# A change to a kernel

A Trainium2 kernel in raw Bass. Each change is traced through the code before it is run; then its result is given, and at the end why.

## The inputs

The reference program's inputs, by name, type and shape:

~~~text
x: float32 [6250, 256]
src: int32 [200000]
dst: int32 [200000]
edge_attr_3: float32 [200000, 3]
L0_gnn_W: float32 [256, 256]
L0_gnn_a_src: float32 [8, 32]
L0_gnn_a_dst: float32 [8, 32]
L0_gnn_edge_W: float32 [256, 3]
L0_gnn_edge_b: float32 [256]
L0_gnn_bias: float32 [256]
L0_mix_Wq: float32 [256, 256]
L0_mix_bq: float32 [256]
L0_mix_Wk: float32 [256, 256]
L0_mix_bk: float32 [256]
L0_mix_Wv: float32 [256, 256]
L0_mix_bv: float32 [256]
L0_mix_Wo: float32 [256, 256]
L0_mix_bo: float32 [256]
L0_mix_W1: float32 [256, 1024]
L0_mix_b1: float32 [1024]
L0_mix_W2: float32 [1024, 256]
L0_mix_b2: float32 [256]
L0_mix_ln1_g: float32 [256]
L0_mix_ln1_b: float32 [256]
L0_mix_ln2_g: float32 [256]
L0_mix_ln2_b: float32 [256]
L0_ffn_W1: float32 [256, 1024]
L0_ffn_b1: float32 [1024]
L0_ffn_Wg: float32 [1024, 8]
L0_ffn_bg: float32 [8]
L0_ffn_Wd: float32 [8, 1024, 256]
L0_ffn_bd: float32 [8, 256]
~~~

## The kernel

This version passes the check below. Parts that the changes do not touch are left out, as marked.

~~~python
from contextlib import ExitStack
import concourse.bass as bass
from concourse import mybir
F32 = mybir.dt.float32
BF16 = mybir.dt.bfloat16
I32 = mybir.dt.int32
I16 = mybir.dt.int16
ALU = mybir.AluOpType
ACT = mybir.ActivationFunctionType
X = mybir.AxisListType.X
ds = bass.ds
N, C, H, D, FF, NE = 6250, 256, 8, 32, 1024, 8
E = 200000
P = 125
T = N // P
SB = T // 2
W2T = 2 * P
KC = C // 128
JF = FF // 128
SE = 512
NS_USED = -(-E // SE)
NCH = 1568
NS = NCH // 4
EP = NCH * 128
ITEMS = NS_USED + T - 1
G = 4
NG = ITEMS // G
assert NG * G == ITEMS
ITP = 456
EB = 4
JE = ITEMS // EB
assert JE * EB == ITEMS
HR = 8 + H * (D + 1)
HO = H * (D + 1)
NM = 3
CLEARS = 11
# ... lines 37 to 42 stand in the diff
HT = 8
NHP = 3
FB3 = [1, 2, 5, 6]
GBC = 28
NT2 = (N + NE * 127) // 128
SROW = C + 4
XROW = SROW + 1
# ... lines 50 to 56 left out
def wait(eng, sem, value):
    if isinstance(value, int) and value <= 0:
        return
    eng.wait_ge(sem, value)
def pipelined(eng, n, stages):
    top = max(lag for lag, _ in stages)
# ... lines 63 to 72 left out
def unrolled(n, stages):
    top = max(lag for lag, _ in stages)
    for s in range(n + top):
# ... lines 76 to 78 left out
def build_program(nc, io):
    stack = ExitStack()
    with stack:
        def sem(name):
            return stack.enter_context(nc.semaphore(name))
        def sems(name, n=2):
            return [sem(f"{name}{i}") for i in range(n)]
        def sb(name, shape, dt=F32, at=stack):
            return at.enter_context(nc.sbuf_tensor(name, shape, dt))
        bank = [stack.enter_context(nc.psum_tensor(f"bank{i}", [128, 512], F32)) for i in range(8)]
        h_tab = nc.dram_tensor("h_tab", (N, HR), F32).ap()
        hsplit = nc.dram_tensor("hsplit", (T, P, 3 * C), BF16).ap()
        attrx = nc.dram_tensor("attrx", (24, EP), BF16).ap()
        dst16 = nc.dram_tensor("dst16", (EP,), I16).ap()
        pen_d = nc.dram_tensor("pen_d", (EP,), F32).ap()
        links = nc.dram_tensor("links", (NS, 4, H, 4), F32).ap()
        accd = nc.dram_tensor("accd", (N, C), F32).ap()
# ... lines 96 to 103 stand in the diff
        ones_s = sb("ones_s", [1, 64])
        e_row = sb("e_row", [1, 64], I32)
# ... lines 106 to 122 stand in the diff
        items_ready, edges_stored, routed_filled, fill_ready = sem("items_ready"), sem("edges_stored"), sem("routed_filled"), sem("fill_ready")
        setup_mm, setup_ev = sem("setup_mm"), sem("setup_ev")
        mem_ab = ExitStack()
        xt = sb("xt", [P, T, C], at=mem_ab)
        mem_a = ExitStack()
        early = gbuf[:, :, :].rearrange("p c w -> p (c w)")
        hs = [early[0:P, 2 * HR * u:2 * HR * (u + 1)].rearrange("p (t c) -> p t c", t=2) for u in range(NHP)]
# ... lines 130 to 138 left out
        mem_a.close()
        mem_b = ExitStack()
# ... lines 141 to 147 left out
        b1m = sb("b1m", [128, JF], at=mem_b)
        mem_a2 = ExitStack()
        late = gbuf[:, 16:GBC, :].rearrange("p c w -> p (c w)")
        wkv = late[:, 0:KC * 2 * C].rearrange("p (k c) -> p k c", k=KC)
        bkv = late[0:P, 1024:1024 + 2 * C]
        kvb = [late[0:P, 1536 + 514 * u:1536 + 514 * (u + 1)] for u in range(2)]
# ... lines 154 to 159 stand in the diff
        zrow = late[0:1, 3076:3208]
        dlast_i = items[0:1, 0:NS]
        dlast = items[0:1, ITP:ITP + NS].bitcast(F32)
        mem_a2.close()
        bs = al[:, 9300:12544]
        eq, rq, qphi = (bs[:, 500 * n:500 * (n + 1)].rearrange("p (k n) -> p k n", k=KC) for n in range(3))
        atT = bs[:, 1500:2000].rearrange("p (u k n) -> p u k n", u=2, k=KC)
        at = [bs[0:P, 2000 + C * u:2000 + C * (u + 1)] for u in range(2)]
# ... lines 168 to 180 left out
        w2m = r1[:, KC * FF:KC * FF + JF * C].rearrange("p (j c) -> p j c", j=JF)
        f1 = r1[:, 4096:4096 + JF * W2T].rearrange("p (j n) -> p j n", j=JF)
        ynT = r1[:, 6400:6400 + KC * W2T].rearrange("p (k n) -> p k n", k=KC)
        mem_b.close()
        mem_ab.close()
        xnT = r1[:, 0:KC * N].rearrange("p (k n) -> p k n", k=KC)
        mem_e = ExitStack()
        dstb = [sb(f"dstb{b}", [P, SE], I16, mem_e) for b in range(EB)]
        att = [sb(f"att{b}", [56, SE], BF16, mem_e) for b in range(EB)]
        hbt = sb("hbt", [P, HT, 3, C], BF16, mem_e)
        oneh_t = [sb(f"oneh_t{q}", [P, SE], BF16, mem_e) for q in range(2)]
        enc = [sb(f"enc{q}", [128, KC, SE], at=mem_e) for q in range(2)]
        prod = [sb(f"prod{q}", [128, KC, SE], at=mem_e) for q in range(2)]
# ... lines 194 to 200 stand in the diff
        dtile = [sb(f"dtile{q}", [128, 4], at=mem_e) for q in range(NDT)]
        dist = [sb(f"dist{q}", [128, 4, P], at=mem_e) for q in range(2)]
        oneh = [sb(f"oneh{q}", [128, 4, P], at=mem_e) for q in range(NM)]
        msg = [sb(f"msg{q}", [128, 4, HO], at=mem_e) for q in range(NM - 1)] + [al[:, spare + 1666:spare + 1666 + 4 * HO].rearrange("p (c w) -> p c w", c=4)]
        link = [sb(f"link{q}", [33, 2, H, 17], at=mem_e) for q in range(2)]
        edge = sb("edge", [33, H, 17], at=mem_e)
        tot = sb("tot", [33, H, 17], at=mem_e)
        fin = [sb(f"fin{q}", [33, 128], at=mem_e) for q in range(2)]
        carry = sb("carry", [128, 2], at=mem_e)
        xs, exr = [small[0], al[:, spare + 1280:spare + 1408]], small[3]
        smax2 = al[:, spare + 1152:spare + 1280]
        fmax, smax = al[:, spare + 128:spare + 256], al[:, spare + 288:spare + 416]
        ends = [al[:, spare + 255 + a:spare + 288 + a] for a in range(2)]
        ex4 = small[4:6]
        top = sb("top", [1, H], at=mem_e)
        dl = sb("dl", [1, 2, H], at=mem_e)
        fac = sb("fac", [P, H], at=mem_e)
# ... lines 218 to 257 stand in the diff
        h_mm, hs_copied, h_stored, hb_stored = sem("h_mm"), sem("hs_copied"), sems("h_stored", NHP), sems("hb_stored", NHP)
        hb1_ready, pool_step, hb_ready, kv_mm = sem("hb1_ready"), sem("pool_step"), sem("hb_ready"), sem("kv_mm")
        kv_added, k_exped, kphi_ready, kv_acc = sem("kv_added"), sem("k_exped"), sem("kphi_ready"), sem("kv_acc")
# ... lines 261 to 266 stand in the diff
        n_ready, den_step, at_ready = sem("n_ready"), sem("den_step"), sem("at_ready")
        t_ready, atT_ready, o_ready, y1_read, y1_ready = sem("t_ready"), sem("atT_ready"), sem("o_ready"), sem("y1_read"), sem("y1_ready")
        ln1_var, ln1_sd, ln_step, yn_ready = sem("ln1_var"), sem("ln1_sd"), sem("ln_step"), sem("yn_ready")
        st_ready = sem("st_ready")
        yT_done, ynT_ready, f_mm, f_relu, g_ready = sem("yT_done"), sem("ynT_ready"), sem("f_mm"), sem("f_relu"), sem("g_ready")
        z_read, ln2_var, ln2_sd, ln2_step = sem("z_read"), sem("ln2_var"), sem("ln2_sd"), sem("ln2_step")
        st2_ready = sem("st2_ready")
        xr_in, acc_ready, acc_stored = sem("xr_in"), sem("acc_ready"), sem("acc_stored")
        item_in, oneh_t_ready, stepped, enc_ready = sems("item_in", EB), sem("oneh_t_ready"), sem("stepped"), sem("enc_ready")
        prod_ready, zeroed = sem("prod_ready"), sem("zeroed")
        links_in, pen_in = sems("links_in"), sems("pen_in")
        x_kept, x_local, ends_read, links_made, carry_read, x_dif, x_exp, ex_kept = (
            sem("x_kept"), sem("x_local"), sem("ends_read"), sem("links_made"), sem("carry_read"), sem("x_dif"), sem("x_exp"), sem("ex_kept"))
        dl_ready, fac_ready, acc_scaled = sem("dl_ready"), sem("fac_ready"), sem("acc_scaled")
        dt_ready, msg_ready, oneh_ready, dist_ready, acc_added = sem("dt_ready"), sem("msg_ready"), sem("oneh_ready"), sem("dist_ready"), sem("acc_added")
        xa_in, x2_step, rstd_ready, pack_ready = sem("xa_in"), sem("x2_step"), sem("rstd_ready"), sem("pack_ready")
        wr_in, routec_in, wd_in, xd_ready, xdt_done, xdT_ready, dh_mm, dh_gelu, lg_mm, lgs_ready, lg_sum, lg_ready = sem("wr_in"), sem("routec_in"), sem("wd_in"), sem("xd_ready"), sem("xdt_done"), sem("xdT_ready"), sem("dh_mm"), sem("dh_gelu"), sem("lg_mm"), sem("lgs_ready"), sem("lg_sum"), sem("lg_ready")
        r_step, r_exp, r_mm, route_ready = sem("r_step"), sem("r_exp"), sem("r_mm"), sem("route_ready")
        sidx_ready, scattered = sem("sidx_ready"), sems("scattered", SK)
        xg_in, xgn_ready, xo_ready, gT_done, gT_ready, gh_mm, gh_gelu, y_ready = sems("xg_in"), sem("xgn_ready"), sem("xo_ready"), sem("gT_done"), sem("gT_ready"), sem("gh_mm"), sem("gh_gelu"), sem("y_ready")
        og_ready, oidx_ready, out_stored = sem("og_ready"), sem("oidx_ready"), sems("out_stored")
        x_t = io["x"].rearrange("(p t) c -> p t c", p=P)
        h_tab_t = h_tab.rearrange("(p t) c -> p t c", p=P)
        hsplit_t = hsplit.rearrange("t p c -> (t p) c").rearrange("(p t) c -> p t c", p=P)
# ... lines 291 to 299 stand in the diff
            with eng.Fori(1, n - 1) as j:
                body(j)
# ... lines 302 to 304 left out
        attr_f = al[:, 784:784 + 4704].rearrange("p (k j) -> p k j", k=3)
        attr_b = [al[:, 5488 + 2352 * n:5488 + 2352 * (n + 1)].bitcast(BF16).rearrange("p (k j) -> p k j", k=3) for n in range(3)]
        EJ = EP // 128
        dst_n = al[:, 5488 + 2 * 2352:5488 + 2 * 2352 + EJ].bitcast(I32)
        TC = T // XC
        pair_i = al[:, 0:2 * EJ].bitcast(I32).rearrange("p (a j) -> p a j", a=2)
        pen_s = al[:, 2 * EJ:3 * EJ]
        NP = NS // 4
        ends_i = al[0:NP, 4704:4768].bitcast(I32).rearrange("p (k j) -> p k j", k=4)
        eqs = al[0:NP, 4768:4816].rearrange("p (k j) -> p k j", k=3)
        tabs = al[0:NP, 4816:4880].rearrange("p (k j) -> p k j", k=4)
        tabx = al[0:NP, 4880:4880 + 16 * 4 * H].rearrange("p (s k h c) -> p s k h c", s=4, k=4, h=H)
# ... lines 317 to 319 left out
        def _(sp):
# ... lines 321 to 328 left out
            sp.dma_start(dst_f[:, :].bitcast(I32), io["dst_t"]).then_inc(dst_in, 16)
# ... lines 330 to 332 left out
                sp.wait_ge(hs_copied, 2 * i + 2)
                sp.dma_start(h_tab_t[:, 2 * i:2 * i + 2, :], hs[i % NHP][:, :, :]).then_inc(h_stored[i % NHP], 16)
# ... lines 335 to 346 stand in the diff
                    for a in range(2):
                        at0 = 1 + 4 * i if a == 0 else 13 - 4 * i
                        sp.dma_start(link[g % 2][32 * a:32 * a + 1, :, :, at0:at0 + 4], links[ds(s[i], 1), 2 * a:2 * a + 2]).then_inc(links_in[g % 2], 16)
            def load_pen(g, s):
                wait(sp, x_dif, g - 1)
                for i in range(G):
                    for c in range(4):
                        row = 32 * c + H * i
                        sp.dma_start(pen[g % 2][row:row + H, 1:128], pen_d[ds(s[i] * SE + 128 * c + 1, 127)].partition_broadcast(H)).then_inc(pen_in[g % 2], 16)
            sp.wait_ge(fill_ready, 2)
            sp.dma_start(routed.rearrange("(t p) c -> p t c", p=128),
                         fill[:, :].unsqueeze(1).to_broadcast([128, NT2, SROW])).then_inc(routed_filled, 16)
# ... lines 359 to 364 stand in the diff
            sp.wait_ge(tables_made, 1)
            sp.dma_start(pen_d.rearrange("(p j) -> p j", p=128), pen_s).then_inc(tables_stored, 16)
            sp.wait_ge(tables_made, 2)
            sp.dma_start(links.rearrange("(p s) k h c -> p s k h c", s=4), tabx).then_inc(tables_stored, 16)
            sp.wait_ge(tables_stored, 32)
            sp.wait_ge(zeroed, CLEARS)
# ... lines 371 to 378 stand in the diff
            sp.dma_start(wgt[:, :, :], io["wgate"]).then_inc(wr_in, 16)
            sp.dma_start(lsum[:, :], io["lsum"]).then_inc(wr_in, 16)
            sp.dma_start(bg[:, :], io["bg"]).then_inc(wr_in, 16)
            sp.dma_start(b1f[:, :], io["b1f"]).then_inc(wr_in, 16)
            sp.wait_ge(stepped, STEPS)
            def x2_load(i):
                wait(sp, x2_step, 8 * i - 4)
                sp.dma_start(xa[:, :, :], accd_t[:, ds(2 * i, 2), :]).then_inc(xa_in, 16)
# ... lines 387 to 389 left out
            def x_load(j):
                for u in range(2):
                    wait(sp, xo_ready, 2 * j + u - 1)
                    sp.dma_start(xg[u][:, :], routed[ds((2 * j + u) * 128, 128), :]).then_inc(xg_in[u], 16)
# ... lines 394 to 397 left out
        def _(pool):
# ... lines 399 to 407 left out
            pool.memset(fill[:, SROW - 1:SROW], float(PAD_NODE)).then_inc(fill_ready, 1)
# ... lines 409 to 418 left out
                    pool.dma_start(hsplit_t[:, 2 * i:2 * i + 2, :], hb[i % NHP].rearrange("p t a c -> p t (a c)")).then_inc(hb_stored[i % NHP], 16)
            for p in range(NHP):
# ... lines 421 to 440 stand in the diff
                cleared[0] += 1
                pool.wait_ge(zeroed, cleared[0])
# ... lines 443 to 446 left out
            clear(tot[:, :, 16:17], -BIG)
            for q in range(2):
# ... lines 449 to 460 stand in the diff
                pool.tensor_tensor(mvr[:, :, 1], mvr[:, :, 1], eps_c[0:P, 0:1].to_broadcast([P, 2]), ALU.add).then_inc(rstd_ready, 1)
                pool.wait_ge(rstd_ready, 2 * i + 1)
                pool.tensor_tensor(mvr[:, :, 1], mvr[:, :, 1], half_c[0:P, 0:1].to_broadcast([P, 2]), ALU.pow).then_inc(rstd_ready, 1)
# ... lines 464 to 466 left out
            pool.tensor_copy(sidx[:, :], x2[:, :, SROW]).then_inc(sidx_ready, 1)
            pool.wait_ge(sidx_ready, 1)
            for t in range(T):
                pool.indirect_dma_start(routed, bass.IndirectOffsetOnAxis(ap=sidx[:, t:t + 1], axis=0), x2[:, t, 0:SROW], None).then_inc(scattered[t % SK], 16)
            def x_store(j):
                for u in range(2):
                    pool.wait_ge(xo_ready, 2 * j + u + 1)
                    wait(pool, out_stored[u], 16 * j)
                    pool.sem_inc(went_on, 1)
                    pool.tensor_copy(oidx[u][:, :], xo[u][:, SROW - 1:SROW]).then_inc(oidx_ready, 1)
                for u in range(2):
                    pool.wait_ge(og_ready, 2 * j + u + 1)
                    pool.wait_ge(oidx_ready, 2 * j + u + 1)
                    pool.sem_inc(went_on, 1)
                    pool.indirect_dma_start(io["out"], bass.IndirectOffsetOnAxis(ap=oidx[u][:, 0:1], axis=0), og[u][:, :], None,
# ... lines 482 to 484 left out
        def _(act):
# ... lines 486 to 491 left out
            def a_xnT(t):
                act.wait_ge(xT_done, t + 1)
                act.activation(xnT[:, :, t * P:(t + 1) * P], bank[t % 2][:, 0:KC * P].rearrange("p (k n) -> p k n", k=KC), ACT.Copy).then_inc(xnT_ready, 1)
            def a_h(t):
# ... lines 496 to 504 left out
                act.activation(hb[p][:, u, 0, :].rearrange("p (k h d) -> p h k d", k=KC, h=H), hn.rearrange("p h (k d) -> p h k d", k=KC), ACT.Copy).then_inc(hs_copied, 1)
# ... lines 506 to 513 left out
            def attr_part(n):
                wait(act, edges_ready, n + 1 if n else 0)
                act.activation(attr_b[n], attr_f, ACT.Copy).then_inc(attr_cast, 1)
# ... lines 517 to 534 left out
            act.dma_start(thr[:, :], io["thr"]).then_inc(consts_in, 16)
            act.dma_start(iota_i[:, :], io["iota_items"].partition_broadcast(64)).then_inc(consts_in, 16)
            act.dma_start(dlast_i, io["dst_last"]).then_inc(consts_in, 16)
            for t in range(T):
                a_exp(t)
                if t == 5:
                    act.wait_ge(edges_ready, 1)
                    act.dma_start(dst16.rearrange("(p j) -> p j", p=128), dst_s).then_inc(edges_stored, 16)
# ... lines 543 to 559 left out
            act.wait_ge(items_ready, 1)
# ... lines 561 to 568 left out
            def b_atT(i):
                act.wait_ge(t_ready, i + 1)
                wait(act, o_ready, i)
                act.activation(atT[:, :, :, :].rearrange("p u k n -> p (u k n)"), bank[3][:, 0:4 * P], ACT.Copy).then_inc(atT_ready, 1)
# ... lines 573 to 580 left out
            def f_ynT(i):
                act.wait_ge(yT_done, i + 1)
                wait(act, f_mm, JF * i)
                act.activation(ynT.rearrange("p k n -> p (k n)"), bank[0][:, 0:KC * W2T], ACT.Copy).then_inc(ynT_ready, 1)
# ... lines 585 to 588 left out
            def f_relu_(i):
                for j in range(JF):
                    act.wait_ge(f_mm, JF * i + j + 1)
                    wait(act, g_ready, JF * (i - 1) + j + 1)
                    act.activation(f1[:, j, :], bank[FB3[j % 4]][:, 0:W2T], ACT.Relu, bias=b1m[:, j:j + 1]).then_inc(f_relu, 1)
            def f_load_x(i):
                wait(act, acc_ready, 2 * i)
                act.dma_start(xr[:, :, :], x_t[:, ds(2 * i, 2), :]).then_inc(xr_in, 16)
            def f_store(i):
                act.wait_ge(acc_ready, 2 * i + 2)
                act.dma_start(acc_t[:, ds(2 * i, 2), :], ac[:, :, :]).then_inc(acc_stored, 16)
# ... lines 600 to 602 left out
            act.wait_ge(items_ready, 1)
            act.wait_ge(zeroed, CLEARS)
            def load_item(b, s):
                act.dma_start(dstb[b][:, :], dst16[ds(s * SE, SE)].partition_broadcast(P)).then_inc(item_in[b], 16)
                for a in range(KC):
                    act.dma_start(att[b][32 * a:32 * a + 24, :], attrx[:, ds(s * SE, SE)]).then_inc(item_in[b], 16)
            def load_tile(t):
                act.dma_start(hbt[:, ds(t & (HT - 1), 1), :, :].rearrange("p t a c -> p (t a c)"), hsplit[ds(t, 1)].rearrange("t p c -> p (t c)")).then_inc(node_in, 16)
# ... lines 611 to 613 left out
                    load_tile(t)
            def e_relu(n):
                wait(act, prod_ready, n - 1)
# ... lines 617 to 626 stand in the diff
            def m_oneh(n):
                q = n % 2
                act.wait_ge(dt_ready, n + 1)
# ... lines 630 to 634 left out
                act.activation(oneh[n % NM][:, :, :], dist[q][:, :, :], ACT.Relu, bias=1.0, scale=-1.0).then_inc(oneh_ready, 1)
            def g_x(g):
                wait(act, x_dif, g - 1)
                act.activation(xs[g % 2], bank[7][:, 0:128], ACT.Copy).then_inc(x_kept, 1)
# ... lines 639 to 641 left out
            def g_keep(g):
                act.wait_ge(ends_read, min(g + 2, NG))
                wait(act, msg_ready, G * (g - 1))
                wait(act, dl_ready, g)
                act.activation(top[:, :], bank[7][0:1, B1:B1 + H], ACT.Copy)
                act.activation(ex4[g % 2][:, :], bank[7][:, A1:A1 + 128], ACT.Copy).then_inc(ex_kept, 1)
            def g_fac(g):
                act.wait_ge(carry_read, min(g + 2, NG))
                wait(act, acc_scaled, g)
                act.activation(fac[:, :], bank[7][0:P, B2:B2 + H], ACT.Exp).then_inc(fac_ready, 1)
            def group_at(k, lag):
                return (k - lag) // G if k >= lag and (k - lag) % G == 0 and (k - lag) // G < NG else None
# ... lines 654 to 657 left out
            s0, t0 = item_regs(act, 0, 0, EB), item_regs(act, 1, 0, EB)
            for b in range(EB):
                load_item(b, s0[b])
# ... lines 661 to 666 stand in the diff
                if (g := group_at(k, 6)) is not None:
                    g_x(g)
                if k < ITEMS:
                    e_relu(k)
                if (g := group_at(k, 13)) is not None:
                    g_keep(g)
# ... lines 673 to 679 stand in the diff
                    m_oneh(k - 13)
                if 0 < k < ITEMS - EB + 1:
# ... lines 682 to 687 stand in the diff
                    s_dt, t_dt = item_regs(act, 0, k - 11), item_regs(act, 1, k - 11)
                if (g := group_at(k, 11)) is not None:
                    g_exp(g)
            act.wait_ge(stepped, STEPS)
            act.wait_ge(acc_added, ITEMS)
            act.dma_start(routec[:, :], io["routec"]).then_inc(routec_in, 16)
            act.dma_start(bdr, io["bd"].rearrange("o c -> (o c)").partition_broadcast(128)).then_inc(wd_in, 16)
            act.dma_start(wd[:, :, :], io["wd"]).then_inc(wd_in, 16)
            act.wait_ge(wr_in, 16 * 5)
            def d_xT(i):
                act.wait_ge(xdt_done, i + 1)
                wait(act, dh_mm, JF * i)
                act.activation(xdT[:, :, 0:W2T], bank[0][:, 0:KC * W2T].rearrange("p (k n) -> p k n", k=KC), ACT.Copy).then_inc(xdT_ready, 1)
            def d_gelu(i):
                wait(act, lg_mm, i)
                for j in range(JF):
                    act.wait_ge(dh_mm, JF * i + j + 1)
                    act.activation(hT[:, j, 0:W2T], bank[FB[j % 4]][:, 0:W2T], ACT.Gelu, bias=b1f[:, j:j + 1]).then_inc(dh_gelu, 1)
            pipelined(act, SB, [(1, d_gelu), (0, d_xT)])
            act.wait_ge(r_step, 2)
            act.activation(rt[1][:, :], rt[0][:, :], ACT.Exp).then_inc(r_exp, 1)
            act.wait_ge(route_ready, 1)
            def x_T(i):
                act.wait_ge(gT_done, i + 1)
                wait(act, gh_mm, JF * i)
                act.activation(xdT.rearrange("p k n -> p (k n)"), bank[0][:, :], ACT.Copy).then_inc(gT_ready, 1)
            def x_gelu(i):
                wait(act, y_ready, 2 * i)
                for j in range(JF):
                    act.wait_ge(gh_mm, JF * i + j + 1)
                    act.activation(hT[:, j, :], bank[FB[j % 4]][:, 0:256], ACT.Gelu, bias=b1f[:, j:j + 1]).then_inc(gh_gelu, 1)
            pipelined(act, NT2 // 2, [(1, x_gelu), (0, x_T)])
        @block.tensor
        def _(pe):
# ... lines 722 to 762 left out
            for t in range(T + 2):
# ... lines 764 to 767 left out
                if t == 9:
                    pe.wait_ge(setup_ev, KC + 1)
                    pe.wait_ge(zeros_set, 4 + NHP)
# ... lines 771 to 776 stand in the diff
            m.then_inc(kv_summed, 1)
            pe.wait_ge(wb_in, 112)
            pe.wait_ge(setup_ev, KC + 2 + 2 * KC)
            def b_q(i):
                wait(pe, qphi_ready, i)
                for o in range(KC):
                    for k in range(KC):
                        m = pe.matmul(bank[0][:, o * W2T:(o + 1) * W2T], wq[:, k, o * 128:(o + 1) * 128], xnT[:, k, ds(i * W2T, W2T)], start=(k == 0), stop=(k == KC - 1))
# ... lines 785 to 816 left out
            def f_hid(i, j):
                if j == 0:
                    pe.wait_ge(ynT_ready, i + 1)
                wait(pe, f_relu, JF * i + j - 3)
# ... lines 821 to 823 left out
            def f_out(i, j):
                pe.wait_ge(f_relu, JF * i + j + 1)
# ... lines 826 to 834 left out
            def e_enc(n):
                b = n % EB
                pe.wait_ge(item_in[b], 48 * (n // EB) + 48)
# ... lines 838 to 860 left out
            def e_sum(n):
# ... lines 862 to 866 left out
                if i == G - 1:
                    pe.wait_ge(asrc_kept, n + 1)
# ... lines 869 to 886 left out
            def m_sum(n):
                pe.wait_ge(msg_ready, n + 1)
# ... lines 889 to 896 left out
            e_enc(0).then_inc(stepped, 1)
            for k in range(ITEMS + LM + 1):
# ... lines 899 to 915 left out
                if k + 1 < ITEMS:
                    e_enc(k + 1).then_inc(stepped, 1)
                else:
                    m_sum(k - LM - 1).then_inc(stepped, 1)
# ... lines 920 to 922 left out
            pe.wait_ge(acc_added, ITEMS)
# ... lines 924 to 930 left out
            def d_ff(i):
                pe.wait_ge(xdT_ready, i + 1)
                for j in range(JF):
                    wait(pe, dh_gelu, JF * i + j - 3)
# ... lines 935 to 937 left out
            def d_part(i):
                wait(pe, lgs_ready, i)
                pe.wait_ge(dh_gelu, JF * i + JF)
# ... lines 941 to 954 left out
            pe.matmul(bank[5][0:P, 0:T * NE], routec[0:P, P:2 * P], rt[2][:, :], start=True, stop=True).then_inc(r_mm, 1)
# ... lines 956 to 963 left out
            def x_ff(i):
                pe.wait_ge(gT_ready, i + 1)
                for j in range(JF):
                    wait(pe, gh_gelu, JF * i + j - 3)
# ... lines 968 to 970 left out
            def x_y(i):
# ... lines 972 to 974 left out
                for u in range(2):
                    wait(pe, og_ready, 2 * i + u - 1)
                    for j in range(JF):
                        if u == 0:
                            pe.wait_ge(gh_gelu, JF * i + j + 1)
# ... lines 980 to 983 left out
        def _(v):
            k_own = [0]
            def own(m):
                k_own[0] += 1
                m.then_inc(own_step, 1)
                v.wait_ge(own_step, k_own[0])
# ... lines 990 to 1038 left out
            def a_phi(t):
                u = t % 2
                v.wait_ge(k_exped, t + 1)
                own(v.tensor_scalar(ek[u][:, :], ek[u][:, :], 1.0, None, ALU.min))
# ... lines 1043 to 1045 left out
            for t in range(T + 1):
# ... lines 1047 to 1050 left out
                if t == 3:
                    v.wait_ge(consts_in, 16 * 8)
                    v.tensor_copy(dlast, dlast_i).then_inc(setup_ev, 1)
                    for n in range(3):
                        own(v.tensor_copy(ewp[:, n, :], ewr[:, :]))
                        own(v.tensor_tensor(ewr[:, :], ewr[:, :], ewp[:, n, :], ALU.subtract))
                    own(v.tensor_scalar(ewr[:, :], ewp[:, 0, :], ewm[:, 0:1], None, ALU.mult))
                    own(v.scalar_tensor_tensor(ewr[:, :], ewp[:, 1, :], ewm[:, 1:2], ewr[:, :], ALU.mult, ALU.add))
                    own(v.scalar_tensor_tensor(ew_bf[0:24, :], ewp[:, 2, :], ewm[:, 2:3], ewr[:, :], ALU.mult, ALU.add))
                    v.tensor_copy(ew_bf[32:56, 128:256], ew_bf[0:24, 128:256])
                    v.wait_ge(edges_in, 32)
                    v.tensor_copy(dst_s, dst_n).then_inc(edges_ready, 1)
                if t == 11:
                    v.wait_ge(setup_mm, 2)
# ... lines 1065 to 1070 stand in the diff
                    v.wait_ge(attr_cast, n + 1)
                    v.tensor_tensor(attr_f, attr_f, attr_b[n], ALU.subtract).then_inc(edges_ready, 1)
# ... lines 1073 to 1078 stand in the diff
            v.wait_ge(wb_in, 112)
            for k in range(KC):
                v.tensor_tensor(kvr[:, k, 0:128], bank[6 + k][:, 0:128], kvm[:, 0:128], ALU.mult).then_inc(setup_ev, 1)
                v.tensor_scalar(kvr[:, k, 128:132], kvm[:, 128:132], bank[6 + k][:, 128:129], None, ALU.mult).then_inc(setup_ev, 1)
            own(v.tensor_tensor(vec[:, 5, :], vec[:, 5, :], gbias, ALU.add))
            v.wait_ge(dst_in, 16)
            own(v.tensor_copy(dst_f[:, :], dst_f[:, :].bitcast(I32)))
            v.wait_ge(tables_in, 32)
            own(v.tensor_tensor(pen_s, pair_i[:, 0, :], pair_i[:, 1, :], ALU.is_equal))
# ... lines 1088 to 1090 left out
            own(v.tensor_tensor(eqs[:, 2, :], ends_i[:, 0, :], ends_i[:, 1, :], ALU.is_equal))
# ... lines 1092 to 1094 left out
            own(v.tensor_copy(tabs[:, 3, :], eqs[:, 1, :]))
            own(v.tensor_scalar(tabs, tabs, BIG, -BIG, ALU.mult, ALU.add))
            for n in range(4):
                four = tabs[:, n, :].rearrange("p (s c) -> p s c", c=4)
                m = v.tensor_copy(tabx[:, :, n, :, :], (four if n < 2 else four[:, :, ::-1]).unsqueeze(2).to_broadcast([NP, 4, H, 4]))
# ... lines 1100 to 1134 left out
            def f_stats(i):
# ... lines 1136 to 1138 left out
                for u in range(2):
# ... lines 1140 to 1142 left out
                    v.sem_inc(went_on, 1)
# ... lines 1144 to 1162 left out
            def f_res(i):
                v.wait_ge(g_ready, JF * i + JF)
# ... lines 1165 to 1174 left out
                for u in range(2):
                    v.wait_ge(st2_ready, 4 * i + u + 3)
                    v.sem_inc(went_on, 1)
# ... lines 1178 to 1198 left out
            v.wait_ge(items_ready, 1)
            v.wait_ge(wb_in, 16 * 12)
            def e_onehot(n, t):
                b = n % EB
                v.wait_ge(item_in[b], 48 * (n // EB) + 48)
                v.tensor_scalar(oneh_t[n % 2][:, :], dstb[b][:, :], nid[0:P, ds(t, 1)], None, ALU.is_equal).then_inc(oneh_t_ready, 1)
# ... lines 1205 to 1251 left out
            def g_delta(g):
                v.wait_ge(ex_kept, g + 1)
                return mark(v.tensor_tensor(dl[0:1, 0, :], fin[g % 2][0:1, 0:H], top[:, :], ALU.subtract))
# ... lines 1255 to 1257 left out
            def g_scale(g, t):
                v.wait_ge(fac_ready, g + 1)
                v.wait_ge(zeroed, CLEARS + 1)
# ... lines 1261 to 1272 stand in the diff
                if n % G == 0:
                    v.wait_ge(acc_scaled, n // G + 1)
                a = acc[:, ds(t, 1), :].rearrange("p t c -> p (t c)")
                v.tensor_tensor(a, a, bank[6][0:P, 0:HO], ALU.add).then_inc(acc_added, 1)
            def group_at(k, lag):
                return (k - lag) // G if k >= lag and (k - lag) % G == 0 and (k - lag) // G < NG else None
            e_onehot(0, item_regs(v, 1, 0)[0])
            for k in range(STEPS):
# ... lines 1281 to 1286 stand in the diff
                g1, g2, g3, g4 = (group_at(k, lag) for lag in (6, 9, 11, 13))
                v.wait_ge(stepped, k + 1)
                if (g := group_at(k, LM + 2)) is not None:
                    g_scale(g, t_acc[k - LM - 2 - n0])
                if 0 <= k - LM - 2 < ITEMS:
                    m_acc(k - LM - 2, t_acc[k - LM - 2 - n0])
                if g2 is not None:
                    g_ends(g2)
                if g3 is not None:
                    g_carry(g3)
                if 0 <= k - 1 < ITEMS:
                    e_prod(k - 1, 0)
                if g1 is not None:
                    known = g_leaky(g1)
                if g3 is not None:
                    known = g_fmax2(g3)
                if 0 <= k - 1 < ITEMS:
                    e_prod(k - 1, 1)
                if g1 is not None:
                    known = g_fmax(g1, known)
                if g3 is not None:
                    known = g_smax2(g3, known)
                if g2 is not None:
                    known = g_chain(g2)
                if k + 1 < ITEMS:
                    e_onehot(k + 1, t_hot[k % G])
                if g1 is not None:
                    g_smax(g1, known)
                if g2 is not None:
                    g_fin(g2, known)
                if g3 is not None:
                    g_dif(g3, known)
# ... lines 1319 to 1325 stand in the diff
            v.wait_ge(wr_in, 16 * 5)
            def d_x2(i):
                t2 = ds(2 * i, 2)
                sums = acc[:, t2, :].rearrange("p t (h e) -> p t h e", h=H)
                v.tensor_scalar(dn[:, 0, :, :], sums[:, :, :, D], 1e-10, None, ALU.max).then_inc(x2_step, 1)
                v.wait_ge(x2_step, 8 * i + 1)
                v.reciprocal(dn[:, 1, :, :], dn[:, 0, :, :]).then_inc(x2_step, 1)
                v.wait_ge(x2_step, 8 * i + 2)
                v.tensor_tensor(ag[:, :, :].rearrange("p t (h d) -> p t h d", h=H), sums[:, :, :, 0:D], dn[:, 1, :, :].unsqueeze(3).to_broadcast([P, 2, H, D]), ALU.mult).then_inc(x2_step, 1)
                v.wait_ge(x2_step, 8 * i + 3)
                v.wait_ge(xa_in, 16 * i + 16)
                v.tensor_tensor(x2[:, t2, 0:C], ag[:, :, :], xa[:, :, :], ALU.add).then_inc(x2_step, 1)
                v.wait_ge(x2_step, 8 * i + 4)
                v.sem_inc(went_on, 1)
                for u in range(2):
                    v.bn_stats(xst2[:, u, :], x2[:, ds(2 * i + u, 1), 0:C].rearrange("p t c -> p (t c)")).then_inc(x2_step, 1)
# ... lines 1342 to 1344 left out
                v.sem_inc(went_on, 1)
                for u in range(2):
                    v.bn_aggr(mvr[:, u, :], xst2[:, u, :]).then_inc(x2_step, 1)
            def d_xn(i):
                v.wait_ge(rstd_ready, 2 * i + 2)
                wait(v, xdt_done, i)
                for u in range(2):
                    v.tensor_scalar(xd[u][:, :], x2[:, ds(2 * i + u, 1), 0:C].rearrange("p t c -> p (t c)"), mvr[:, u, 0:1], mvr[:, u, 1:2], ALU.subtract, ALU.mult).then_inc(xd_ready, 1)
                v.tensor_scalar(x2[:, ds(2 * i, 2), C:C + 2], mvr[:, :, :], 1.0, None, ALU.mult).then_inc(pack_ready, 1)
            def d_lgs(i):
                v.wait_ge(lg_mm, i + 1)
                wait(v, lg_sum, i)
                v.tensor_copy(lgs, bank[3][:, 0:W2T]).then_inc(lgs_ready, 1)
# ... lines 1358 to 1409 left out
            def x_xn(i):
                for u in range(2):
                    v.wait_ge(xg_in[u], 16 * i + 16)
                    wait(v, gT_done, i)
                    v.tensor_scalar(xgn[u][:, :], xg[u][:, 0:C], xg[u][:, C:C + 1], xg[u][:, C + 1:C + 2], ALU.subtract, ALU.mult).then_inc(xgn_ready, 1)
            def x_out(i):
                for u in range(2):
# ... lines 1417 to 1419 left out
                    v.scalar_tensor_tensor(og[u][:, :], bank[3 + u][:, 0:C], xo[u][:, C + 2:C + 3], xo[u][:, 0:C], ALU.mult, ALU.add).then_inc(og_ready, 1)
            def x_keep(i):
# ... lines 1422 to 1424 left out
                for u in range(2):
# ... lines 1426 to 1428 left out
                    v.tensor_scalar(xo[u][:, C:SROW], xg[u][:, C:SROW], 1.0, None, ALU.mult).then_inc(xo_ready, 1)
# ... lines 1430 to 1432 left out
def kernel(x, src, dst, edge_attr_3, L0_gnn_W, L0_gnn_a_src, L0_gnn_a_dst, L0_gnn_edge_W, L0_gnn_edge_b, **w):
# ... lines 1434 to 1455 left out
    first, last = dst_p.reshape(NCH, 128)[:, 0], dst_p.reshape(NCH, 128)[:, 127]
# ... lines 1457 to 1466 left out
    thr = np.zeros((64, 3), f32)
# ... lines 1468 to 1508 left out
    io = {n: nc.dram_tensor(f"{n}_in", a.shape, _mybir.dt.from_np(a.dtype), kind="ExternalInput").ap() for n, a in data.items()}
# ... lines 1510 to 1513 left out
~~~

## The check

Each version is built for the chip and then run in the instruction-level simulator with its race detector on. The run must end, and the outputs must be finite and agree with the reference within bounds. A version can fail by a data race, a semaphore race, a deadlock, NaN or inf, wrong values, a read of memory that it has not written, or a refusal by the build. The simulator fills memory that was never written with NaN and refuses most reads of bytes that still belong to an earlier tile. The race detector takes semaphore waits and drains, with what follows from them, as order. Queue order serves between TensorE's matmuls and transposes, except in the row-tile case below; on another engine it does not order a compute instruction's write after an earlier compute instruction's read, whatever the distance. It also counts as data races, when nothing orders them, two engines on one PSUM bank and 32-partition quadrant, reads included; two matmuls from different row tiles of one tiling mode into one bank and quadrant; and two Pool instructions in which different Q7 cores both read or both write the same 16 partitions, the cores being counted from each operand's start partition. A wait on an engine's compute instruction covers its earlier compute instructions. Most reads of SBUF or PSUM bytes last written under another tensor's name are refused, padding included.

## Change 1, to the kernel above

~~~diff
--- before.py
+++ after.py
@@ -37,6 +37,11 @@
 NDT = 4
 RING = 16
 RING_B = 7
+RING_AT = NCH * H - (RING - RING_B) * 4 * HR
+RING_END = NCH * H + RING_B * 4 * HR
+NSG = NS // G
+assert NSG * G == NS
+NI = 16
 NGS = 6
 LM = 14
 STEPS = ITEMS + LM + 2
@@ -96,8 +101,8 @@
         routed = nc.dram_tensor("routed", (NT2 * 128, SROW), F32).ap()
         ident = sb("ident", [128, 128])
         r1 = sb("r1", [128, T * HO])
-        al = sb("al", [128, NCH * H])
-        items = sb("items", [1, 2 * ITP], I32)
+        al = sb("al", [128, RING_END])
+        items = sb("items", [1, 3 * ITP], I32)
         nid = sb("nid", [128, T])
         eps_c = sb("eps_c", [128, 1])
         half_c = sb("half_c", [128, 1])
@@ -106,17 +111,17 @@
         fill = sb("fill", [128, SROW])
         ew_bf = sb("ew_bf", [56, C], BF16)
         eb, adst = sb("eb", [128, KC]), sb("adst", [128, KC])
-        dst_s = al[:, NCH * H - EP // 256:].bitcast(I16)
+        dst_s = al[:, NCH * H - EP // 256:NCH * H].bitcast(I16)
         gather_mem = ExitStack()
         dst_f = sb("dst_f", [128, NCH], at=gather_mem)
-        gbuf = sb("gbuf", [128, GBC, HR], at=gather_mem)
-        idx = [sb(f"idx{q}", [128, 4 * G], I32, gather_mem) for q in range(2)]
-        def slot(n):
-            b = n % RING
-            if b < RING_B:
-                return gbuf[:, 4 * b:4 * b + 4, :]
-            at0 = (b - RING_B) * 4 * HR
-            return al[:, at0:at0 + 4 * HR].rearrange("p (c w) -> p c w", c=4)
+        gbuf = al[:, NCH * H:RING_END].rearrange("p (c w) -> p c w", w=HR)
+        idx = [sb(f"idx{q}", [128, 4 * G], I32, gather_mem) for q in range(NI)]
+        ring = al[:, RING_AT:RING_END].rearrange("p (j w) -> p j w", w=HR)
+        def slot(m):
+            b = (m + RING - RING_B) % RING
+            return ring[:, 4 * b:4 * b + 4, :]
+        def slot_of(m):
+            return ring[:, ds(((m + (RING - RING_B)) & (RING - 1)) * 4, 4), :]
         consts_in, x_in, wa_in, edges_in, wkv_in = sem("consts_in"), sems("x_in", XC), sem("wa_in"), sem("edges_in"), sem("wkv_in")
         edges_ready, attr_cast = sem("edges_ready"), sem("attr_cast")
         own_step = sem("own_step")
@@ -154,6 +159,7 @@
         ek = [late[0:P, 2564 + C * u:2564 + C * (u + 1)] for u in range(2)]
         kphi = ek
         lastb = early[0:64, 3656:3656 + ITP]
+        lastm = al[0:64, 0:ITP]
         thr = sb("thr", [64, 3], at=mem_a2)
         cnt = sb("cnt", [64, 2], at=mem_a2)
         iota_i = early[0:64, 3200:3200 + ITP]
@@ -194,7 +200,7 @@
         hsel = sb("hsel", [128, G, 32], at=mem_e)
         tbase = sb("tbase", [128, T], at=mem_e)
         iota_n = sb("iota_n", [128, P], at=mem_e)
-        spare = (RING - RING_B) * 4 * HR
+        spare = 0
         apad = [al[:, spare + 896 + 128 * q:spare + 1024 + 128 * q] for q in range(2)]
         pen = [al[:, spare + 1408 + 129 * q:spare + 1408 + 129 * (q + 1)] for q in range(2)]
         small = [al[:, spare + 128 * n + 32 * (n // 3):spare + 128 * (n + 1) + 32 * (n // 3)] for n in range(6)]
@@ -218,40 +224,38 @@
         mem_e.close()
         gather_mem.close()
         acc = r1[0:P, 0:T * HO].rearrange("p (t c) -> p t c", t=T)
-        mem_2 = ExitStack()
-        wd = sb("wd", [128, NE, JF * C], at=mem_2)
         mem_d = ExitStack()
+        al2 = sb("al2", [128, 4864], at=mem_d)
+        xg = [sb(f"xg{u}", [128, SROW], at=mem_d) for u in range(2)]
+        xo = [sb(f"xo{u}", [128, SROW], at=mem_d) for u in range(2)]
+        og = [sb(f"og{u}", [128, C], at=mem_d) for u in range(2)]
+        xa = sb("xa", [P, 2, C], at=mem_d)
+        ag = sb("ag", [P, 2, C], at=mem_d)
+        xst2 = sb("xst2", [P, 2, 6], at=mem_d)
+        mvr = sb("mvr", [P, 2, 2], at=mem_d)
+        dn = sb("dn", [P, 2, 2, H], at=mem_d)
         wgt = sb("wgt", [128, JF, 32], at=mem_d)
         lsum = sb("lsum", [128, NE], at=mem_d)
         b1f = sb("b1f", [128, JF], at=mem_d)
         bg = sb("bg", [P, NE], at=mem_d)
-        below_prod = sb("below_prod", [128, 232], at=mem_d)
         w1f = sb("w1f", [128, KC, FF], at=mem_d)
-        xa = sb("xa", [P, 2, C], at=mem_d)
-        dn = sb("dn", [P, 2, 2, H], at=mem_d)
-        ag = sb("ag", [P, 2, C], at=mem_d)
-        xst2 = sb("xst2", [P, 2, 6], at=mem_d)
-        mvr = sb("mvr", [P, 2, 2], at=mem_d)
         lg = sb("lg", [P, T, NE], at=mem_d)
-        rt = [al[0:P, T * NE * i:T * NE * (i + 1)] for i in range(5)] + [al[0:P, 8000:8000 + T * NE]]
         rs = [sb(f"rs{i}", [P, 64], at=mem_d) for i in range(4)]
         rsi = sb("rsi", [P, 8], I32, mem_d)
         ejt = sb("ejt", [1, 64 * NE], at=mem_d)
         routec = sb("routec", [128, 125 + 125 + 400 + 8 + 64 + 1 + 50], at=mem_d)
         xd = [sb(f"xd{u}", [P, C], at=mem_d) for u in range(2)]
         sidx = sb("sidx", [P, T], I32, mem_d)
-        xg = [sb(f"xg{u}", [128, SROW], at=mem_d) for u in range(2)]
-        xgn = [al[:, 8400 + C * u:8400 + C * (u + 1)] for u in range(2)]
-        xo = [sb(f"xo{u}", [128, SROW], at=mem_d) for u in range(2)]
         oidx = [sb(f"oidx{u}", [128, 1], I32, mem_d) for u in range(2)]
-        og = [sb(f"og{u}", [128, C], at=mem_d) for u in range(2)]
         mem_d.close()
-        mem_2.close()
+        rt = [al[0:P, T * NE * i:T * NE * (i + 1)] for i in range(6)]
+        xgn = [al[:, 2400 + C * u:2400 + C * (u + 1)] for u in range(2)]
+        wd = al[:, RING_END - NE * JF * C:].rearrange("p (e q) -> p e q", e=NE)
         x2 = r1[0:P, 0:T * HO].rearrange("p (t c) -> p t c", t=T)
-        lgs = al[:, 7296:7296 + W2T]
-        hT = al[:, 2176:2176 + JF * 256].rearrange("p (j n) -> p j n", j=JF)
-        xdT = al[:, 4352:4352 + KC * 256].rearrange("p (k n) -> p k n", k=KC)
-        bdr = al[:, 4864:4864 + NE * C]
+        lgs = al2[:, 4608:4608 + W2T]
+        hT = al2[:, 0:JF * 256].rearrange("p (j n) -> p j n", j=JF)
+        xdT = al2[:, 2048:2048 + KC * 256].rearrange("p (k n) -> p k n", k=KC)
+        bdr = al2[:, 2560:2560 + NE * C]
         node_in = sem("node_in")
         var_ready = sem("var_ready")
         xn_ready, xT_done, xnT_ready, zeros_set = sem("xn_ready"), sem("xT_done"), sem("xnT_ready"), sem("zeros_set")
@@ -261,6 +265,7 @@
         kv_summed = sem("kv_summed")
         went_on = sem("went_on")
         idx_in, gathered, asrc_kept = sems("idx_in"), sems("gathered", NGS), sem("asrc_kept")
+        rows_in = sem("rows_in")
         tables_in, tables_made, tables_stored, dst_in = sem("tables_in"), sem("tables_made"), sem("tables_stored"), sem("dst_in")
         wb_in = sem("wb_in")
         q_ready, q_exped, qphi_ready = sem("q_ready"), sem("q_exped"), sem("qphi_ready")
@@ -291,9 +296,9 @@
         acc_t = accd.rearrange("(p t) c -> p t c", p=P)
         accd_t = accd.rearrange("(t p) c -> p t c", p=P)
         def item_regs(eng, which, first, count=4):
-            top = [NS - 1, T - 1][which]
+            low, top = [(0, NS - 1), (0, T - 1), (1, STEPS)][which]
             return nc.values_load_multi_w_load_instructions(
-                items[0:1, ds(which * ITP + first, count)], engines=[eng.engine], min_val=0, max_val=top,
+                items[0:1, ds(which * ITP + first, count)], engines=[eng.engine], min_val=low, max_val=top,
                 skip_runtime_bounds_check_because="the table is built within these bounds")[1]
         def rounds(eng, n, body):
             body(0)
@@ -335,12 +340,9 @@
             sp.dma_start(dst_n, io["dst"].rearrange("(p j) -> p j", p=128)).then_inc(edges_in, 16)
             sp.dma_start(attr_f, io["attr"].rearrange("k (p j) -> p k j", p=128)).then_inc(edges_in, 16)
             def load_idx(g):
-                s = item_regs(sp, 0, G * g)
-                if g >= 2:
-                    for n in range(G * (g - 2), G * (g - 1)):
-                        sp.wait_ge(gathered[n % NGS], 64 * (n // NGS) + 64)
-                for i in range(G):
-                    sp.dma_start(idx[g % 2][:, 4 * i:4 * i + 4], io["src_s"][ds(s[i], 1)].rearrange("s p c -> p (s c)")).then_inc(idx_in[g % 2], 16)
+                wait(sp, rows_in, G * (g - NI) + G)
+                wait(sp, idx_in[g % 2], 16 * (g // 2))
+                sp.dma_start(idx[g % NI][:, :].rearrange("p (s c) -> p s c", c=4), io["src_s"][G * g:G * g + G].rearrange("s p c -> p s c")).then_inc(idx_in[g % 2], 16)
             def load_links(g, s):
                 wait(sp, links_made, g - 1)
                 for i in range(G):
@@ -359,6 +361,7 @@
             sp.wait_ge(items_ready, 1)
             load_idx(0)
             load_idx(1)
+            load_idx(2)
             sp.wait_ge(edges_stored, 16 * (len(COMBO) + 1))
             sp.dma_start(pair_i, io["dst_pair"]).then_inc(tables_in, 16)
             sp.dma_start(ends_i, io["dst_ends"]).then_inc(tables_in, 16)
@@ -371,8 +374,8 @@
             for g in range(2, NG + 2):
                 s_two = item_regs(sp, 0, G * (g - 2))
                 load_links(g - 2, s_two)
-                if g < NG:
-                    load_idx(g)
+                if g + 1 < NSG:
+                    load_idx(g + 1)
                 load_pen(g - 2, s_two)
             sp.wait_ge(stepped, ITEMS + 3)
             sp.dma_start(w1f[:, :, :], io["w1f"]).then_inc(wr_in, 16)
@@ -421,20 +424,25 @@
                 pool.wait_ge(h_stored[p], 16 * len(range(p, SB, NHP)))
             pool.wait_ge(hb_ready, T)
             pool.wait_ge(kv_summed, 1)
-            def gather(n):
-                g = n // G
-                if n % G == 0:
-                    pool.wait_ge(idx_in[g % 2], 64 * (g // 2) + 64)
-                wait(pool, gathered[n % NGS], 64 * (n // NGS))
-                wait(pool, msg_ready, n - RING + 1)
-                wait(pool, stepped, min(n, STEPS) if n >= RING else 0)
+            def rows_landed(m):
+                pool.wait_ge(gathered[m % NGS], 64 * (m // NGS) + 64)
+                pool.sem_inc(rows_in, 1)
+            def gather(m, after=None):
+                g = m // G
+                if m % G == 0:
+                    pool.wait_ge(idx_in[g % 2], 16 * (g // 2) + 16)
+                if after is not None:
+                    pool.wait_ge(stepped, after & 511)
                 pool.sem_inc(went_on, 1)
                 for c in range(4):
-                    k = 4 * (n % G) + c
-                    pool.indirect_dma_start(slot(n)[:, c, :], None, h_tab, bass.IndirectOffsetOnAxis(ap=idx[g % 2][:, k:k + 1], axis=0)).then_inc(gathered[n % NGS], 16)
-            for n in range(RING_B):
-                gather(n)
+                    k = 4 * (m % G) + c
+                    pool.indirect_dma_start(slot(m)[:, c, :], None, h_tab, bass.IndirectOffsetOnAxis(ap=idx[g % NI][:, k:k + 1], axis=0)).then_inc(gathered[m % NGS], 16)
+                    if c == 2 and m > 0:
+                        rows_landed(m - 1)
+            for m in range(RING_B):
+                gather(m)
             pool.wait_ge(acc_stored, 16 * SB)
+            pool.wait_ge(tables_stored, 32)
             cleared = [0]
             def clear(a, value):
                 pool.memset(a, value).then_inc(zeroed, 1)
@@ -449,12 +457,17 @@
                 clear(fin[q][:, :], 0.0)
             clear(edge[:, :, 0:1], -BIG)
             clear(al[:, spare + 256:spare + 288], 0.0)
-            pool.wait_ge(tables_stored, 32)
-            for n in range(RING_B, RING_B + 4):
-                gather(n)
+            for m in range(RING_B, RING_B + 4):
+                gather(m)
             clear(r1[:, :], 0.0)
-            for n in range(RING_B + 4, ITEMS):
-                gather(n)
+            for m in range(RING_B + 4, RING):
+                gather(m)
+            pool.wait_ge(items_ready, 1)
+            for g in range(RING // G, NSG):
+                free = item_regs(pool, 2, G * g, G)
+                for i in range(G):
+                    gather(G * g + i, free[i])
+            rows_landed(NS - 1)
             pool.wait_ge(stepped, STEPS)
             def d_rstd(i):
                 pool.wait_ge(x2_step, 8 * i + 8)
@@ -617,10 +630,10 @@
                 for k in range(KC):
                     m = act.activation(enc[n % 2][:, k, :], bank[k][:, :], ACT.Relu, bias=eb[:, k:k + 1])
                 m.then_inc(enc_ready, 1)
-            def keep_asrc(n):
+            def keep_asrc(n, s):
                 i = n % G
-                act.wait_ge(gathered[n % NGS], 64 * (n // NGS) + 64)
-                act.activation(apad[(n // G) % 2].rearrange("p (c i h) -> p c i h", c=4, i=G)[:, :, i, :], slot(n)[:, :, 0:H], ACT.Copy).then_inc(asrc_kept, 1)
+                act.wait_ge(rows_in, (s & 511) + 1)
+                act.activation(apad[(n // G) % 2].rearrange("p (c i h) -> p c i h", c=4, i=G)[:, :, i, :], slot_of(s)[:, :, 0:H], ACT.Copy).then_inc(asrc_kept, 1)
             def m_dt(n, s, t):
                 wait(act, dist_ready, n - NDT + 1)
                 act.activation(dtile[n % NDT][:, :], dst_f[:, ds(4 * s, 4)], ACT.Identity, bias=tbase[:, ds(t, 1)]).then_inc(dt_ready, 1)
@@ -661,6 +674,7 @@
                 if b > 0:
                     next_tile(t0[b], t0[b - 1])
             act.wait_ge(wb_in, 16 * 12)
+            s_kept = [s0[3]] + list(s0[0:3])
             s_next, t_next = item_regs(act, 0, EB - 1, EB), item_regs(act, 1, EB - 2, EB + 1)
             for k in range(STEPS):
                 act.wait_ge(stepped, k + 1)
@@ -673,7 +687,7 @@
                 if (g := group_at(k, 15)) is not None:
                     g_fac(g)
                 if 0 <= k - 1 < ITEMS:
-                    keep_asrc(k - 1)
+                    keep_asrc(k - 1, s_kept[k % G])
                 if 0 <= k - 12 < ITEMS:
                     m_dt(k - 12, s_dt[k % G], t_dt[k % G])
                 if 0 <= k - 13 < ITEMS:
@@ -682,6 +696,8 @@
                     b = k % EB
                     load_item((b - 1) % EB, s_next[b])
                     next_tile(t_next[b + 1], t_next[b])
+                if k % EB == EB - 1:
+                    s_kept = s_next
                 if k % EB == EB - 1 and k + 1 < ITEMS:
                     s_next, t_next = item_regs(act, 0, k + EB, EB), item_regs(act, 1, k - 1 + EB, EB + 1)
                 if k % G == G - 1 and 0 <= k - 11 < ITEMS:
@@ -771,6 +787,7 @@
                     pe.matmul(bank[2][0:64, 0:NS], ones_s[:, :], dlast, start=True, stop=True).then_inc(setup_mm, 1)
                 if t == 17:
                     pe.wait_ge(setup_ev, KC + 2)
+                    pe.matmul(bank[2][0:1, 0:ITP], thr[:, 2:3], lastm, start=True, stop=True)
                     pe.matmul(bank[3][0:1, 0:ITP], thr[:, 2:3], lastb[:, :], start=True, stop=True).then_inc(setup_mm, 1)
             for k in range(KC):
                 m = pe.matmul(bank[6 + k][:, 0:129], zrow[:, 0:128], zrow[:, 0:129], start=False, stop=True, skip_group_check=True)
@@ -1065,6 +1082,7 @@
                     own(v.tensor_scalar(lastb[:, 0:NS], bank[2][0:64, 0:NS], thr[:, 0:1], None, ALU.is_lt))
                     own(v.tensor_reduce(cnt[:, 0:1], lastb[:, 0:NS], X, ALU.add))
                     own(v.tensor_tensor(cnt[:, 1:2], cnt[:, 0:1], thr[:, 1:2], ALU.add))
+                    own(v.tensor_scalar(lastm, iota_i[:, :], cnt[:, 0:1], None, ALU.is_ge))
                     v.tensor_scalar(lastb[:, :], iota_i[:, :], cnt[:, 1:2], None, ALU.is_ge).then_inc(setup_ev, 1)
                 if t in (8, 14):
                     n = (8, 14).index(t)
@@ -1073,6 +1091,9 @@
                 if t == 20:
                     v.wait_ge(setup_mm, 3)
                     own(v.tensor_tensor(lastb[0:1, :], iota_i[0:1, :], bank[3][0:1, 0:ITP], ALU.subtract))
+                    own(v.tensor_tensor(lastm[0:1, :], iota_i[0:1, :], bank[2][0:1, 0:ITP], ALU.add))
+                    own(v.tensor_scalar(lastm[0:1, :], lastm[0:1, :], 1.0, None, ALU.add))
+                    own(v.scalar_tensor_tensor(items[0:1, 2 * ITP + RING:2 * ITP + NS], lastm[0:1, 0:NS - RING], float(LM + 2), lastm[0:1, RING - 2:NS - 2], ALU.add, ALU.max))
                     own(v.tensor_copy(items[0:1, ITP:2 * ITP], bank[3][0:1, 0:ITP]))
                     v.tensor_scalar(items[0:1, 0:ITP], lastb[0:1, :], float(NS - 1), None, ALU.min).then_inc(items_ready, 1)
             v.wait_ge(kv_summed, 1)
@@ -1261,12 +1282,11 @@
                 wait(v, acc_added, G * g)
                 a = acc[:, ds(t, 1), :].rearrange("p t (h e) -> p (t h) e", h=H)
                 v.tensor_tensor(a, a, fac[:, :].unsqueeze(2).to_broadcast([P, H, D + 1]), ALU.mult).then_inc(acc_scaled, 1)
-            def m_msg(n):
+            def m_msg(n, s):
                 g, i = n // G, n % G
                 v.wait_ge(ex_kept, g + 1)
-                v.wait_ge(gathered[n % NGS], 64 * (n // NGS) + 64)
                 w = ex4[g % 2][:, :].rearrange("p (c i h) -> p c i h", c=4, i=G)[:, :, i, :]
-                v.tensor_tensor(msg[n % NM][:, :, :].rearrange("p c (h e) -> p c h e", h=H), slot(n)[:, :, 8:HR].rearrange("p c (h e) -> p c h e", h=H),
+                v.tensor_tensor(msg[n % NM][:, :, :].rearrange("p c (h e) -> p c h e", h=H), slot_of(s)[:, :, 8:HR].rearrange("p c (h e) -> p c h e", h=H),
                                 w.unsqueeze(3).to_broadcast([128, 4, H, D + 1]), ALU.mult).then_inc(msg_ready, 1)
             def m_acc(n, t):
                 wait(v, acc_added, n)
@@ -1281,6 +1301,9 @@
                 if k % G == 0:
                     if k + 1 < ITEMS:
                         t_hot = item_regs(v, 1, k + 1, G)
+                    if k + G > LM and k - LM < ITEMS:
+                        m0 = max(0, k - LM)
+                        s_msg = item_regs(v, 0, m0)
                     if k + G > LM + 2:
                         n0 = max(0, k - LM - 2)
                         t_acc = item_regs(v, 1, n0)
@@ -1319,7 +1342,7 @@
                 if g4 is not None:
                     known = g_delta(g4)
                 if 0 <= k - LM < ITEMS:
-                    m_msg(k - LM)
+                    m_msg(k - LM, s_msg[k - LM - m0])
                 if g4 is not None:
                     g_delta2(g4, known)
             v.wait_ge(acc_added, ITEMS)
~~~

### Trace

1. The diff in order.
- Constants: RING_AT = 12544 - 9·1088 = 2752, RING_END = 12544 + 7·1088 = 20160, NSG = 98, NI = 16.
- `al` grows to 20160 columns; `items` gets a third table.
- `gbuf` becomes a view of `al`; `idx` gets 16 buffers; `slot`/`slot_of` index by edge block.
- `lastm` is al[0:64, 0:456]; `spare` = 0.
- `mem_d` is reordered with `al2`; `wd`, `rt`, `xgn` become views of `al`.
- New semaphore `rows_in`; `item_regs` gets table 2.
- SP `load_idx` reads fixed rows.
- Pool gathers 392 blocks, with `rows_landed` and register waits.
- ACT `keep_asrc` and DVE `m_msg` take the block register.
- PE adds a matmul in bank 2; DVE builds the third table.

2. Geometry. HR = 272, so a slot has 1088 columns. For m = 0, b = 9, at 2752 + 9792 = 12544, the old gbuf start. For m = 6, b = 15, ending at 20160. For m = 7, b = 0, at 2752. For m = 15, b = 8, ending at 12544. Scratch at spare = 0 ends at 1666 + 1056 = 2722, below 2752. `slot_of` gives the same b by masking. These agree.

3. Are the release values right? `lastm` counts boundaries with cnt0 <= s. Row 0 then holds L(s) + 1, where L(s) is the last item using block s. The table writes m = 16..391 as max(L(m-16) + 1 + 16, L(m-2) + 1). PE starts with stepped = 1 and step k brings it to k + 2. Item n's message is made at DVE step n + 14, and the last PE expression shows m_sum(k - 15), hence k = n + 15, stepped n + 17. That equals L + 17. The maximum is 439 + 17 = 456 = STEPS, below 512. The reuse order closes with that wait for `m_msg`; ACT's copy is earlier and feeds `e_sum` through `asrc_kept`.

4. Can this table deadlock? Block s is marked landed within gather(s+1), which waits for at most max(L(s-15) + 17, L(s-1) + 1). The first item of s is n0 = L(s-1) + 1 >= L(s-15) + 15. `keep_asrc(n0)` runs at ACT step n0 + 1, after stepped >= n0 + 2 >= L(s-15) + 17. PE reaches that count through e_enc(n0 + 1), or through m_sum(424) when n0 = 439, and neither needs this copy. The exact equality still progresses.

5. Semaphores. m and m + 6 share `gathered[m % 6]`. `rows_landed(m)` waits 64·(m//6) + 64 inside gather(m+1), before gather(m+6). No two gathers compete for one threshold. `idx_in[g % 2]` is likewise held by the new wait for 16·(g//2). Only Pool increments `rows_in`, each time after a completion wait.

6. Index buffers. load_idx(16) waits rows_in >= 4, so blocks 0..3, the users of idx[0], have landed. Last, load_idx(97) waits rows_in >= 328, covering blocks up to 327, the former users of idx[1]. In a middle trip g = 50, load_idx(51) comes after load_links(48), around item step 193; block 204 is not needed before item 204. This supplies early enough.

7. Table construction. `lastm` occupies columns 0..455, clear of `attr_f` at 784. Its writes use `own`; PE waits `setup_ev`, and DVE waits `setup_mm` 3. `pair_i` is loaded over it only after items_ready. The bank 2 matmul follows DVE's earlier reading through `setup_ev` KC + 2. Other early users of bank 2 or of al[0:784] are in omitted lines. Pool waits `items_ready` before reading registers from `items`.

8. Phase-two storage. `al2` takes 19456 bytes, with `bdr` at bytes 10240..18432 of mem_d. If mem_d starts at dst_f, idx lies at 6272..7296, so `bdr` avoids idx. `hT` overlaps idx, but its first write depends on `rstd_ready`, which Pool raises after its final landing wait. w1f at about 31072..39264 overlaps enc and part of prod[0]; at stepped 443, enc(439) and prod(438) are consumed. Exact e_sum placement is omitted.

9. Where is `wd` now? RING_END - 8·8·256 = 20160 - 16384 = 3776, so it covers al columns 3776..20160. The views `rt` (to 2400) and `xgn` (to 2912) are below. The question is whether every gather into this range is finished when ACT issues `act.dma_start(wd[:, :, :], io["wd"])`.

10. The last gather is m = 391: b = (391 + 9) % 16 = 0, columns 2752..3840. Its chunk c = 3 writes 2752 + 816 = 3568 to 3840. This shares columns 3776..3839 with `wd`, 64 columns on 128 partitions.

11. What does ACT know then? The only landing wait is `act.wait_ge(rows_in, (s & 511) + 1)`. ITEMS = 391 + 49 = 440, and the final item has s = 439 - 49 = 390. The clamp to 391 affects only entries from 440 on, the unused tail. So ACT waits for rows_in >= 391 at most. That increment is made by `rows_landed(390)` within gather(391), after c == 2 and before c = 3 is even issued. It says nothing about chunk 3.

12. Could another wait supply the order? Before `wd`, ACT has `stepped` STEPS and `acc_added` ITEMS. PE and DVE use blocks only up to 390. The completion of block 391 is seen in `rows_landed(NS - 1)`, which is Pool's own wait, and its `rows_in` = 392 is awaited by nobody printed. The next Pool product, `rstd_ready`, is consumed later, in DVE's d_xn. The ACT lines from `wait_ge(acc_added, ITEMS)` through the `wd` load are printed contiguously. The Trainium skill's DMA page states that nothing orders DMAs across the engines and that the full completion semaphore is the available order. Gather chunk 3 and the wd load are thus unordered writes.

13. Neighbouring blocks. Block 390 sits in b = 15 and has landed through rows_in = 391; blocks before it are covered too. The fault is confined to the all-padding block 391. In time that gather probably finishes well before, so values may come out right, but a detector working from waits still sees the two writes.

14. Forecast: the ring and table arithmetic hold. The fault to expect is a data race between gather(391), c = 3, and ACT's `wd` load on al[:, 3776:3840]. It depends on no unusual schedule, only on the missing order. The main reservation is the omitted lines of the edge phase.

Verdict before the run: it fails with a data race (chance of passing: 14 in 100).

### Result

The version failed with a data race.

~~~text
RaceCondition: Single-core race (core 0)
WRITE(al) without proper synchronization with prior op WRITE(al) that updates gathered1 to 4224, but this WRITE only waited on gathered1 >= 4160. Both are SDMA packets (numbered per (queue, engine) ring, over the whole run, in the order their producers registered them): prior is packets on SWDGE queue 0 (qPoolDynamic) engines 0,1,2,3,4,5,6,7,8,9,10,11,12,13,14,15 (#1592 on engine 0); current is packets on HWDGE queue of Activation (qActDynamicHW) engines 0,1,2,3,4,5,6,7,8,9,10,11,12,13,14,15 (#1453 on engine 0): different DMA queues, and nothing but a waited semaphore orders packets across que [cut]
Prior Instruction I-23998 :  PL DMACopy out=[dt.float32@al_set+3568:[[20160, 128], [1, 272]]] in=[dt.float32@h_tab_set:[[272, 6250], [1, 272]], dt.int32@idx1_set+15:[[16, 128], [1, 1]], R[Pool_last_index_23996]] queue=qPoolDynamic mode=Copy oob_is_err=True cce_op=AluOpType.bypass single_packet=False ant_dge_precooked=False  update:S[gathered1]+=16
Current Instruction I-63560 : ACT DMACopy out=[dt.float32@al_set+3776:[[20160, 128], [1, 16384]]] in=[dt.float32@wd_in_set:[[16384, 128], [1, 16384]]] queue=qActDynamicHW mode=Copy oob_is_err=True cce_op=AluOpType.bypass single_packet=False ant_dge_precooked=True  update:S[wd_in]+=16
~~~

## Trying a fix

Step 11 found it: the prior I-23998 is block 391's chunk 3, which takes `gathered1` to 4224; the current I-63560 is ACT's `wd` load, knowing only 4160. ACT must wait for `rows_in` at NS, counted by `rows_landed(NS - 1)`. The message is cut after "across que".

~~~diff
--- before.py
+++ after.py
@@ -709,4 +709,5 @@
             act.dma_start(routec[:, :], io["routec"]).then_inc(routec_in, 16)
             act.dma_start(bdr, io["bd"].rearrange("o c -> (o c)").partition_broadcast(128)).then_inc(wd_in, 16)
+            act.wait_ge(rows_in, NS)
             act.dma_start(wd[:, :, :], io["wd"]).then_inc(wd_in, 16)
             act.wait_ge(wr_in, 16 * 5)
~~~

`rows_in` reaches 392 only after Pool has waited for `gathered1` at 4224, so the load follows every gather. Pool raises it before its own wait for STEPS, and block 391's release is at most 456, which ACT has already awaited, so no cycle forms. DVE's later write of `xgn[1]` over columns 2752 to 2911 follows `rstd_ready`. The remaining risk is a second race in the rearranged phase-two storage, where some readers are left out. Chance of passing: 77 in 100.

The patched version passed the check.

The run confirms that ACT's wait for `rows_in` at NS closes the race in the simulator; the patched version was not run on a chip. The patch cures the fault with one line and keeps the whole change. The load gives up only its freedom to start before Pool has counted the last block. No other printed place needs the same wait. The feared second race in phase-two storage did not appear.

## Why change 1 failed

The deciding rule is in the message and on the Trainium skill's DMA page: DMAs on different queues or engines are not ordered by themselves; a completion semaphore that is waited for in full orders them.

Before the change, Pool gathered once per item, and `keep_asrc` on ACT waited for each item's `gathered` count. No fetch was without a consumer on the engine that loads `wd`.

On a chip the same order is missing, and a late gather could overwrite part of the weights in `wd`. Such a delay is unlikely and was not run.

The trace in hindsight. The forecast before the run was right, by the real cause; steps 9 to 12 decided it.

Step 3 is false in "The maximum is 439 + 17 = 456". The table uses L(m-16) for m up to 391, so s is at most 375 and L at most 375 + 49 = 424, giving 441. The other term is at most 438 + 1 = 439. The bound of 512 still holds. Step 1 is wrong that `rt` and `xgn` become views of `al`: the removed lines already made them such views, so they only move, and of the three only `wd` is new in `al`. Step 2 is wrong to call column 12544 "the old gbuf start": the removed lines made `gbuf` a tensor of its own, and column 12544 is where the new view begins. The slot positions hold.

Steps 7 and 8 leaned on omitted lines for early `al` users and `e_sum`. Step 13's timing was a guess. The patched version's pass settles the doubts about ring, release table and storage for the simulator.

To carry over. When a prefetch loop is changed to fetch every block, including one no item uses, check that whatever later reuses that block's slot is ordered after its full completion, by a wait of its own or through another engine's wait, since waits made by consumers of earlier blocks do not cover it.
